# A change to a kernel

A Trainium2 kernel in Tile. Each change is traced through the code before it is run; then its result is given, and at the end why.

## The inputs

The reference program's inputs, by name, type and shape:

~~~text
x: float32 [4, 512, 256]
ctx_1024: float32 [4, 1024, 256]
mask_1x1xSxS2_ik0: int32 [1, 1, 512, 1024]
L0_attn_w_qkv: float32 [256, 3072]
L0_attn_w_o: float32 [1024, 256]
L0_attn_log_p: float32 [16, 1, 1]
L0_attn_log_a: float32 [16, 1, 1]
L0_attn_w1: float32 [32, 32]
L0_attn_b1: float32 [32]
L0_attn_w2: float32 [32, 16]
L0_attn_b2: float32 [16]
L0_xattn_Wq: float32 [256, 256]
L0_xattn_Wk: float32 [256, 256]
L0_xattn_Wv: float32 [256, 256]
L0_xattn_Wo: float32 [256, 256]
L0_xattn_bo: float32 [256]
L0_ffn_Wq: float32 [256, 512]
L0_ffn_Wk: float32 [256, 512]
L0_ffn_Ws: float32 [256, 40]
L0_ffn_Wd: float32 [256, 40]
L0_ffn_Wv: float32 [5, 256, 64]
L0_ffn_Wo: float32 [5, 64, 256]
L1_attn_W_qkv: float32 [768, 256]
L1_attn_W_o: float32 [256, 256]
L1_xattn_w_q: float32 [256, 256]
L1_xattn_b_q: float32 [256]
L1_xattn_w_k: float32 [256, 256]
L1_xattn_b_k: float32 [256]
L1_xattn_w_v: float32 [256, 256]
L1_xattn_b_v: float32 [256]
L1_xattn_w_o: float32 [256, 256]
L1_xattn_b_o: float32 [256]
L1_ffn_gate_w: float32 [32, 256]
L1_ffn_gate_bias: float32 [32]
L1_ffn_w_gate: float32 [32, 128, 256]
L1_ffn_w_up: float32 [32, 128, 256]
L1_ffn_w_down: float32 [32, 256, 128]
L1_ffn_sh_gate: float32 [256, 256]
L1_ffn_sh_up: float32 [256, 256]
L1_ffn_sh_down: float32 [256, 256]
~~~

## The kernel

This version passes the check below. Parts that the changes do not touch are left out, as marked.

~~~python
from contextlib import ExitStack
import numpy as np
import concourse.bass as bass
import concourse.tile as tile
from concourse import mybir
from concourse.masks import make_identity
F32 = mybir.dt.float32
BF16 = mybir.dt.bfloat16
I32 = mybir.dt.int32
AF = mybir.ActivationFunctionType
ALU = mybir.AluOpType
AX = mybir.AxisListType
PSUM = bass.MemoryType.PSUM
P = 128
B, S, D = 4, 512, 256
NT = B * S // P
TB = S // P
SC = 1024
H = 16
FH, FE, FD = 8, 5, 64
E, NX = 32, 34
EPS = 1e-5
BIG = -float(2 ** 30)
NEG = -1e30
class Ctx:
    pass
def t_(pool, shape, dtype, tag, bufs=None):
    return pool.tile(list(shape), dtype, name=tag, tag=tag, bufs=bufs)
def moments(k, work, b):
    nc = k.nc
    mv = t_(work, [P, TB, 2], F32, "ln_mv", 2)
    rstd = t_(work, [P, TB], F32, "ln_rstd", 2)
    def tile_(i):
        st = t_(work, [P, 6], F32, "ln_st", 2)
        nc.vector.bn_stats(out=st, in_=k.x[:, b * TB + i, :])
        nc.vector.bn_aggr(out=mv[:, i, :], in_=st)
    def root():
        nc.vector.tensor_scalar(rstd, mv[:, :, 1], EPS, None, ALU.add)
        nc.gpsimd.tensor_tensor(rstd, rstd, k.mhalf[:, 0:TB], ALU.pow)
    return mv, rstd, [lambda i=i: tile_(i) for i in range(TB)] + [root]
def normed(k, work, b, mv, rstd):
    xn = t_(work, [P, TB, D], F32, "ln_xn", 1)
    for i in range(TB):
        k.nc.vector.tensor_scalar(
            xn[:, i], k.x[:, b * TB + i, :], mv[:, i, 0:1], rstd[:, i : i + 1],
            ALU.subtract, ALU.mult,
        )
    return xn
def transposed(k, xn, xnT, i):
    tp = k.ps()
    for c in range(2):
        k.nc.tensor.transpose(tp[:, c * P : (c + 1) * P], xn[:, i, c * P : (c + 1) * P], k.ident)
    k.nc.scalar.copy(
        xnT[:, :, i * P : (i + 1) * P], tp[:, 0:256].rearrange("p (c t) -> p c t", c=2)
    )
def layernorm_T(k, work, b, xnT):
    mv, rstd, units = moments(k, work, b)
    for u in units:
        u()
    xn = normed(k, work, b, mv, rstd)
    for i in range(TB):
        transposed(k, xn, xnT, i)
def proj(k, out, lhsT, rhs, start=True, stop=True):
    for c in range(2):
        k.nc.tensor.matmul(
            out, lhsT=lhsT(c), rhs=rhs(c), start=start and c == 0, stop=stop and c == 1
        )
def add_to_x(k, tok, y):
    k.nc.vector.tensor_tensor(k.x[:, tok, :], k.x[:, tok, :], y, ALU.add)
def l0_attn(k, a):
    nc = k.nc
    with ExitStack() as ctx:
        wp = ctx.enter_context(k.tc.tile_pool(name="a0_w", bufs=1))
        work = ctx.enter_context(k.tc.tile_pool(name="a0_work", bufs=1))
        dp = ctx.enter_context(k.tc.tile_pool(name="a0_dram", bufs=1, space=bass.MemoryType.DRAM))
        hpp = ctx.enter_context(k.tc.tile_pool(name="a0_hp", bufs=1, space=PSUM))
        ring = ctx.enter_context(k.tc.tile_pool(name="a0_ring", bufs=6, space=PSUM))
# ... lines 78 to 107 left out
        xnTs, scr, sts, shifts, hds = {}, {}, {}, {}, {}
        def norm(b):
            xnTs[b] = t_(work, [P, 2, S], F32, "xnT", 1)
            layernorm_T(k, work, b, xnTs[b])
        def turned(b, side, g):
            w = t_(work, [P, 2, 2, P], F32, "wqk", 3)
            nc.sync.dma_start(out=w, in_=a["l0a_wqk"][:, side, g])
            xnT = xnTs[b]
            tc_ = t_(work, [P, 2, S], F32, "rope_c", 1)
            ts_ = t_(work, [P, 2, S], F32, "rope_s", 1)
            for half in range(2):
                ps = k.ps()
                proj(k, ps, lambda c: w[:, half, c, :], lambda c: xnT[:, c, :])
                nc.vector.tensor_tensor(tc_[:, half], ps, cs[:, 0, :], ALU.mult)
                nc.vector.tensor_tensor(ts_[:, half], ps, cs[:, 1, :], ALU.mult)
            nc.gpsimd.tensor_tensor(qk[:, side, 0, g, :], tc_[:, 0], ts_[:, 1], ALU.subtract)
            nc.gpsimd.tensor_tensor(qk[:, side, 1, g, :], tc_[:, 1], ts_[:, 0], ALU.add)
        def values(b, i, n):
            ps = k.ps()
            proj(
                k, ps, lambda c: xnTs[b][:, c, i * P : (i + 1) * P],
                lambda c: wv[:, c, n * 512 : (n + 1) * 512],
            )
            nc.scalar.copy(v[:, i, n * 512 : (n + 1) * 512], ps)
# ... lines 132 to 157 left out
        def fetch(b, ib):
            n = (ib + 1) * P
            of = scr.pop((b, ib)).rearrange("(q g i) h j -> q (i h) g j", q=4, g=4)
            sts[b, ib] = []
            for q in range(4):
                st = t_(work, [P, 4, S - P + P * (ib % 2)], F32, f"st{ib % 2}", 4)
                nc.sync.dma_start(out=st[:, :, :n], in_=of[q])
                sts[b, ib].append(st)
        def hidden(b, ib, g):
            n = ib * P + 8 * g + 8
            s = sts[b, ib][g // 4][:, g % 4, :]
            hp = t_(hpp, [P, 2, 512], F32, "hp")
            for half in range(2):
                rows = slice(half * 64, half * 64 + 64)
                nc.tensor.matmul(hp[:, half, :n], lhsT=w1s[rows], rhs=s[rows, :n], start=True, stop=True)
            hd = hds[b, ib, g] = t_(work, [P, 2, S], F32, "hd", 2)
            nc.vector.tensor_tensor(hd[:, :, :n], hp[:, :, :n], hk[:, :, S - n :], ALU.add)
            nc.scalar.activation(hd[:, :, :n], hd[:, :, :n], AF.Gelu)
            nc.gpsimd.tensor_tensor(s[:, :n], s[:, :n], kerm[:, S - n :], ALU.add)
# ... lines 177 to 192 left out
        def softmax(b, ib, half):
            shift = shifts.pop((b, ib, half))
            den = t_(work, [P, 8], F32, "den", 2)
            for j in range(8):
                g = half * 8 + j
                n = ib * P + 8 * g + 8
                s = sts[b, ib][g // 4][:, g % 4, :]
                nc.scalar.activation(
                    s[:, :n], s[:, :n], AF.Exp, bias=shift[:, j : j + 1], accum_out=den[:, j : j + 1]
                )
                if g < 15:
                    nc.gpsimd.memset(s[:, n : (ib + 1) * P], 0.0)
            nc.vector.reciprocal(den, den)
            for j in range(8):
                g = half * 8 + j
                n = ib * P + 8 * g + 8
                s = sts[b, ib][g // 4][:, g % 4, :]
                nc.gpsimd.tensor_scalar(s[:, :n], s[:, :n], den[:, j : j + 1], None, ALU.mult)
# ... lines 211 to 236 left out
                        lhsT=v[:, jb, h * 64 : h * 64 + 64], rhs=pj[:, h, :], start=True, stop=True,
                    )
            if jb == 0:
                nc.scalar.copy(oT, op)
            else:
                nc.vector.tensor_tensor(oT, op, oT, ALU.add)
        def rows(b, ib):
            oT = oTs.pop((b, ib))
            sts.pop((b, ib))
            y = k.ps()
            for c in range(8):
                nc.tensor.matmul(
                    y[:, :D], lhsT=oT[:, c, :], rhs=wo[:, c, :], start=c == 0, stop=c == 7
                )
            add_to_x(k, b * TB + ib, y[:, :D])
        def begin_list(b):
            out = [(1.5, lambda: norm(b))]
            return out + [(3.6, lambda s=s, g=g: turned(b, s, g)) for g in range(4) for s in range(2)]
        def value_list(b):
            return [(1.8, lambda i=i, n=n: values(b, i, n)) for i in range(TB) for n in range(2)]
        def score_list(b, ib):
            ng = (4, 2, 1, 1)[ib]
            return [
                (0.45 * (ib + 1) * ng, lambda g=g: scores(b, ib, g, ng)) for g in range(0, 4, ng)
            ]
        def output_list(b, ib, hf):
            out = []
            for jb in range(ib + 1):
                out += [(1.5, lambda jb=jb: turn(b, ib, hf, jb)), (1.5, lambda jb=jb: output(b, ib, hf, jb))]
            for i in range(1, len(out) - 1, 2):
                out[i], out[i + 1] = out[i + 1], out[i]
            if hf:
                out.append((3.5, lambda: rows(b, ib)))
            return out
        with k.tc.manual_schedule(
            engines={mybir.EngineType.PE, mybir.EngineType.Activation}
        ):
            for _, f in begin_list(0) + score_list(0, 0) + score_list(0, 1) + value_list(0):
                f()
            fetch(0, 0)
            first, free, last = [], [], None
            for t, (b, ib) in enumerate(blocks):
                if t + 2 < len(blocks):
                    nb, ni = blocks[t + 2]
                    if ni == 0:
                        free += begin_list(nb)
                    free += score_list(nb, ni)
                fetched = t + 1 == len(blocks)
                gap = 2.6 + 8 * (0.35 + 0.13 * (ib + 1))
                before, due = None, 0.0
                for g in range(16):
                    hidden(b, ib, g)
                    if g == 1 and last:
                        softmax(*last, 1)
                    if g == 9:
                        softmax(b, ib, 0)
                    if g == 4 and last:
                        first += output_list(*last, 1)
                        if ib == 0:
                            first += value_list(b)
                    if g == 5:
                        before = len(first)
                    if g == 13:
                        first += output_list(b, ib, 0)
                    rest = sum(x for x, _ in first + free)
                    if g < 4 and last:
                        rest += 3.0 * blocks[t - 1][1] + 6.5 + 14.0 * (ib == 0)
                    if g < 13:
                        rest += 3.0 * (ib + 1)
                    share = max(1.0, (rest - 14.0 - (0, 2, 1)[(g < 4) + (g < 12)] * 7.0) / (16 - g))
                    due = min(due, 0.0) + (share + 6.0 if g in (3, 11) else share)
                    while due > 0.0 and (free or first):
                        x, f = first.pop(0) if first else free.pop(0)
                        if before:
                            before -= 1
                        f()
                        due -= x
                    if g == 12:
                        while before:
                            first.pop(0)[1]()
                            before -= 1
                    if before == 0 and not fetched:
                        fetch(*blocks[t + 1])
                        fetched = True
                    if g:
                        refined(b, ib, g - 1)
                refined(b, ib, 15)
                last = (b, ib)
            softmax(*last, 1)
            for _, f in first + free + output_list(*last, 1):
                f()
NORM = 2 * TB + 2
class Part:
    def __init__(self, prep, nk, y_rows, causal=False, masked=None):
        self.prep, self.nk, self.y_rows, self.causal, self.masked = prep, nk, y_rows, causal, masked
def heads16(k, work, parts, first, more=()):
    nc = k.nc
    ng = 4 * len(parts)
    part = lambda g: parts[min(g, ng - 1) // 4]
    size = lambda g: part(g).nk // P
    plain = not any(p.causal or p.masked for p in parts)
    late = 1 if plain else 2
    start = [0]
    for g in range(ng):
        start.append(start[-1] + size(g))
    seq = [(g, s) for g in range(ng) for s in range(size(g))]
    total = len(seq)
    slots, pos, ptr = [], {}, 0
    for t in range(total):
        lead = size(seq[min(t + 3, total - 1)][0]) + 2
        while ptr < min(t + lead, total):
            slots.append((None, ptr))
            ptr += 1
        pos[t] = len(slots)
        slots.append((t, ptr if ptr < total else None))
        ptr += ptr < total
    at_first = {u: i for i, (_, u) in enumerate(slots) if u is not None}
    def slot(t):
        return pos[0] + t if t < 0 else pos[t] if t < total else pos[total - 1] + t - total + 1
    batch, mx, q2s, pts, avs, uns, ons, oTs = {}, {}, {}, {}, {}, {}, {}, {}
    def on_pe(g, h):
        return part(g).masked is not None and h >= 2
    def step(t, u, heads):
        pa, pb = {}, {}
        if t:
            g, kb = t
            this = part(g)
            kT, c = batch[g // 4][1], g % 4
            q0 = kb * P if this.causal else 0
            w = S - q0
            if t not in pts:
                pts[t] = t_(work, [P, 4, 512], F32, "pT", 3)
            pT = pts[t]
        if u:
            ug, s = u
            other = part(ug)
            nh = other.nk // 512
            uqT, ukT = batch[ug // 4][:2]
            uc = ug % 4
            qb, kh = ((1, 0, 3, 2)[s], 0) if other.causal else divmod(s, nh)
            uw = (qb + 1) * P if other.causal else 512
            if ug not in mx:
                mx[ug] = t_(work, [P, TB, nh, 4], F32, f"mx{nh}", 3)
        for h in heads:
            if t:
                pa[h] = k.ps()
            if u:
                pb[(h + 2) % 4] = k.ps()
        for h in heads:
            if t:
                rows = slice(h * 32, h * 32 + 32)
                nc.tensor.matmul(
                    pa[h][:, :w], lhsT=kT[rows, c, kb * P : (kb + 1) * P], rhs=q2s[g][rows, q0:],
                    start=True, stop=not on_pe(g, h), tile_position=(h * 32, 0),
                )
            if u:
                r = (h + 2) % 4
                rows = slice(r * 32, r * 32 + 32)
                nc.tensor.matmul(
                    pb[r][:, :uw], lhsT=uqT[rows, uc, qb * P : (qb + 1) * P],
                    rhs=ukT[rows, uc, kh * 512 : kh * 512 + uw],
                    start=True, stop=True, tile_position=(r * 32, 0),
                )
        for h in pa:
            if on_pe(g, h):
                nc.tensor.matmul(
                    pa[h], lhsT=k.identb, rhs=this.masked["mask_kT"][:, kb, :], start=False,
                    stop=True,
                )
        for h in pa:
            nc.scalar.activation(pT[:, h, :w], pa[h][:, :w], AF.Exp)
        if t and this.causal:
            block = pT[:, heads[0] : heads[-1] + 1, 0:P]
            nc.gpsimd.affine_select(
                out=block, in_=block, compare_op=ALU.is_ge, fill=0.0, base=0,
                pattern=[[0, len(heads)], [1, P]], channel_multiplier=-1,
            )
        if t and this.masked and heads[-1] == 3:
            nc.vector.tensor_tensor(
                pT[:, 0:2], pT[:, 0:2],
                this.masked["keep_kT"][:, kb, :].unsqueeze(1).to_broadcast([P, 2, 512]), ALU.min,
            )
        for r in pb:
# ... lines 420 to 428 left out
            nc.vector.tensor_tensor_reduce(
                out=junk[:, :uw], in0=pb[r][:, :uw], in1=mask,
                scale=1.0, scalar=-3.0e38, op0=ALU.add, op1=ALU.max, accum_out=to,
            )
    def lowest(g):
        m = mx.pop(g)
        if part(g).nk > 512:
            m2 = t_(work, [P, TB, 4], F32, "m2", 2)
            nc.vector.tensor_tensor(m2, m[:, :, 0, :], m[:, :, 1, :], ALU.max)
        else:
            m2 = m[:, :, 0, :]
        nc.vector.tensor_scalar(k.m4[g % 2][:, :, :, 16], m2, -1.0, None, ALU.mult)
    def fold(g):
        tp = k.ps()
        for qb in range(TB):
            nc.tensor.transpose(
                tp[:, qb * P : (qb + 1) * P], k.m4[g % 2][:, qb].rearrange("p h e -> p (h e)"),
                k.ident,
            )
        q2s[g] = t_(work, [P, S], F32, "q2", 2)
        nc.vector.tensor_tensor(q2s[g], tp, batch[g // 4][0][:, g % 4, :], ALU.add)
    def output(g, kb):
        v, c = batch[g // 4][2], g % 4
        nkb = size(g)
        q0 = kb * P if part(g).causal else 0
        pT = pts.pop((g, kb))
        if kb == 0:
            avs[g] = t_(k.avp, [P, 512], F32, "av")
        for h in range(4):
            nc.tensor.matmul(
                avs[g][h * 32 : h * 32 + 32, q0:],
                lhsT=v[:, kb, (c * 4 + h) * 32 : (c * 4 + h) * 32 + 32],
                rhs=pT[:, h, : S - q0], start=kb == 0, stop=kb == nkb - 1,
                tile_position=(0, h * 32),
            )
        if kb == nkb - 1:
            uns[g] = t_(work, [P, 512], F32, "un", 1)
            nc.scalar.copy(uns[g], avs.pop(g))
    def divide(g):
        un = uns.pop(g)
        tp = k.ps()
        for qb in range(TB):
            nc.tensor.transpose(tp[:, qb * P : (qb + 1) * P], un[:, qb * P : (qb + 1) * P], k.ident)
        tp = tp.rearrange("p (q h e) -> p q h e", q=TB, h=4)
        rec = t_(work, [P, TB, 4, 1], F32, "rec", 2)
        nc.vector.reciprocal(rec, tp[:, :, :, 16:17])
        if g % 2 == 0:
            ons[g // 2] = t_(work, [P, TB, 8, 16], F32, "on", 1)
        nc.vector.tensor_tensor(
            ons[g // 2][:, :, g % 2 * 4 : g % 2 * 4 + 4, :], tp[:, :, :, 0:16],
            rec.to_broadcast([P, TB, 4, 16]), ALU.mult,
        )
    def turn(g):
        b, c = g // 4, g % 4 // 2
        on = ons.pop(g // 2)
        tp = k.ps()
        for qb in range(TB):
            nc.tensor.transpose(
                tp[:, qb * P : (qb + 1) * P], on[:, qb].rearrange("p h e -> p (h e)"), k.ident
            )
        if c == 0:
            oTs[b] = t_(work, [P, 2, S], F32, "oT", 1)
        nc.scalar.copy(oTs[b][:, c, :], tp)
    def rows(j, i):
        parts[j].y_rows(i, oTs[j][:, :, i * P : (i + 1) * P])
    todo = {}
    def at(i, f, *x):
        todo.setdefault(i, []).append((f, x))
    def begin(j):
        qT, kT, v, units = parts[j].prep()
        batch[j] = qT, kT, v
        return units
    ET = mybir.EngineType
    with k.tc.manual_schedule(engines={ET.PE, ET.DVE, ET.Pool, ET.SP}):
        units = begin(0)
        for u in units[:first]:
            u()
        units = units[first:]
        for i, u in enumerate(units):
            at(i * (pos[0] - 2) // len(units), u)
        for g in range(ng):
            end = slot(start[g + 1] + late)
            at(slot(start[g] - 3), lowest, g)
            at(slot(start[g] - 2), fold, g)
            at(end, divide, g)
            if g % 2:
                at(end + 1, turn, g)
            if g % 4 == 3:
                for i in range(TB):
                    at(end + 2 + i // (1 if size(g) > 4 else 2), rows, g // 4, i)
        for j in range(1, len(parts)):
            i0 = at_first[start[4 * j - 4]] + 1
            i1 = slot(start[4 * j - 4]) + 1
            i2 = at_first[start[4 * j]] - (4 if parts[j].causal else 2)
            def divide_up(j=j, i0=i0, i1=i1, i2=i2):
                units = begin(j)
                for i, u in enumerate(units[:NORM]):
                    at(i0 + i * (i1 - i0) // NORM, u)
                for i, u in enumerate(units[NORM:]):
                    at(i1 + i * (i2 - i1) // (len(units) - NORM), u)
            at(i0 - 1, divide_up)
        for i, u in enumerate(more):
            at(pos[0] + 2 + i * (total - size(0)) // len(more), u)
        for i in range(len(slots) + late + 6):
            t, u = slots[i] if i < len(slots) else (None, None)
            this = seq[t] if t is not None else None
            ahead = seq[u] if u is not None else None
            both = this and ahead
            if this or ahead:
                step(this, ahead, (0, 1) if both else (0, 1, 2, 3))
            done = t - late if t is not None else i - len(slots) + total - late
            if (t is not None or i >= len(slots)) and 0 <= done < total:
                output(*seq[done])
            if both:
                step(this, ahead, (2, 3))
            for f, x in todo.pop(i, ()):
                f(*x)
def pools16(k, ctx, name):
    wp = ctx.enter_context(k.tc.tile_pool(name=name + "_w", bufs=1))
    work = ctx.enter_context(k.tc.tile_pool(name=name + "_work", bufs=1))
    ring = ctx.enter_context(k.tc.tile_pool(name=name + "_ring", bufs=7, space=PSUM))
    k.avp = ctx.enter_context(k.tc.tile_pool(name=name + "_av", bufs=1, space=PSUM))
    k.ps = lambda: t_(ring, [P, 512], F32, "ps")
    return wp, work
def padded(k, wp, nk, a):
    nc = k.nc
    k.m4, bufs = [], []
    for i in range(2):
        k.m4.append(t_(wp, [P, TB, 4, 32], F32, f"m4_{i}"))
        bufs.append((
            t_(wp, [P, 4, S], F32, f"qT{i}"), t_(wp, [P, 4, nk], F32, f"kT{i}"),
            t_(wp, [P, nk // P, 512], F32, f"v{i}"),
        ))
    def preset(i, lo=0, hi=nk):
        qT, kT, v = bufs[i]
        ve = v[:, lo // P : hi // P].rearrange("p b (h e) -> p (b h) e", e=32)
        if i == lo == 0:
            for m4 in k.m4:
                nc.gpsimd.memset(m4, 0.0)
        nc.gpsimd.memset(kT[:, :, lo:hi], 0.0)
        for h in range(4):
            r = h * 32 + 16
            nc.sync.dma_start(out=kT[r : r + 1, :, lo:hi], in_=a["ones"][:, :, lo:hi])
        if lo == 0:
            nc.gpsimd.memset(qT, 0.0)
        nc.gpsimd.memset(ve[:, :, 17:32], 0.0)
        nc.gpsimd.memset(ve[:, :, 16:17], 1.0)
    return bufs, preset
def spread(k, to, of, rows=((0, 0, 16),), eng=None):
    to = to.rearrange("p (c j) n -> p j c n", j=2)
    for h in range(8):
        for a, b, n in rows:
            r = h % 4 * 32 + a
            (eng or k.nc.sync).dma_start(
                out=to[r : r + n, h // 4], in_=of[h * 16 + b : h * 16 + b + n]
            )
def pools(k, ctx, name):
    wp = ctx.enter_context(k.tc.tile_pool(name=name + "_w", bufs=1))
    work = ctx.enter_context(k.tc.tile_pool(name=name + "_work", bufs=1))
    k.big = ctx.enter_context(k.tc.tile_pool(name=name + "_big", bufs=2, space=PSUM))
    k.small = ctx.enter_context(k.tc.tile_pool(name=name + "_small", bufs=2, space=PSUM))
    k.ps = lambda: t_(k.small, [P, 512], F32, "small")
    return wp, work
def load(k, wp, a, name, dtype=F32, eng=None, tag=None):
    w = t_(wp, a[name].shape, dtype, tag or name)
    (eng or k.nc.sync).dma_start(out=w, in_=a[name])
    return w
def l0_xattn(k, a):
    with ExitStack() as ctx:
        wp, work = pools16(k, ctx, "l0x")
        bufs, preset = padded(k, wp, SC, a)
        k.masked, more = masks(k, work, a)
        parts = cross(k, a, "l0x_", wp, work, bufs, preset)
        heads16(k, work, parts, 23, more=more)
def l1_heads(k, a):
    with ExitStack() as ctx:
        wp, work = pools16(k, ctx, "l1")
        bufs, preset = padded(k, wp, SC, a)
        parts = causal(k, a, wp, work, bufs, preset)
        parts += cross(k, a, "l1x_", wp, work, bufs, None, k.masked)
        heads16(k, work, parts, 19)
def cross(k, a, pre, wp, work, bufs, preset, masked=None):
    nc = k.nc
    if True:
        rest = {}
        def fetch(*names):
            for n in names:
                if n == "keep_kT":
                    of = t_(wp, [P, 2560], F32, "held").bitcast(BF16)[:, : SC // P * S]
                    rest[n] = of.rearrange("p (b q) -> p b q", b=SC // P)
                else:
                    rest[n] = t_(wp, masked[n].shape, masked[n].dtype, n)
                nc.sync.dma_start(out=rest[n], in_=masked[n])
        def later():
            for n in ("wk", "wq", "bqk", "wo", "bo", "wv") + ("bv",) * (masked is not None):
                rest[n] = load(k, wp, a, pre + n, tag="l1_wv" if masked and n == "wv" else None)
            if masked:
                fetch("scale", "mask_q")
            else:
                rest["scale"] = t_(wp, [P, S], F32, "scale")
                nc.gpsimd.memset(rest["scale"], 0.25)
        def bias():
            wo = rest["wo"]
            bvb = t_(work, [P, 2, P], F32, "un", 1)
            nc.vector.tensor_copy(bvb, rest["bv"].unsqueeze(2).to_broadcast([P, 2, P]))
            ps = k.ps()
            proj(k, ps[:, :D], lambda c: bvb[:, c, :], lambda c: wo[:, c, :])
            nc.vector.tensor_tensor(rest["bo"], ps[:, :D], rest["bo"], ALU.add)
        def prep(b):
            cT = t_(work, [P, 2, SC], F32, "cT", 1)
            nc.sync.dma_start(out=cT, in_=a["ctxT"][:, b])
            if b == 0:
                later()
            xnT = t_(work, [P, 2, S], F32, "xnT", 1)
            qT, kT, v = bufs[b % 2]
            xs = {}
            mv, rstd, stats = moments(k, work, b)
            def norm():
                if b == 0 and masked:
                    bias()
                xs[0] = normed(k, work, b, mv, rstd)
                xb = k.x[:, b * TB : (b + 1) * TB, :]
                nc.gpsimd.tensor_tensor(xb, xb, rest["bo"].unsqueeze(1).to_broadcast([P, TB, D]), ALU.add)
            def keys(c, n):
                if n == c == 0:
                    xs["k"] = t_(work, [P, 2, SC], F32, "stage", 1)
                cols = slice(n * 256, (n + 1) * 256)
                ps = k.ps()
                proj(
                    k, ps[:, :256], lambda i: rest["wk"][:, i, c * P : (c + 1) * P],
                    lambda i: cT[:, i, cols],
                )
                nc.scalar.activation(
                    xs["k"][:, c, cols], ps[:, :256], AF.Identity, bias=rest["bqk"][:, 2 + c : 3 + c]
                )
                if c and n == SC // 256 - 1:
                    spread(k, kT, xs["k"])
            def values(kb):
                ps = k.ps()
                proj(
                    k, ps[:, :D], lambda i: cT[:, i, kb * P : (kb + 1) * P], lambda i: rest["wv"][:, i, :]
                )
                nc.scalar.copy(
                    v[:, kb, :].rearrange("p (h e) -> p h e", e=32)[:, :, 0:16],
                    ps[:, :D].rearrange("p (h e) -> p h e", e=16),
                )
            def queries(c, n):
                if n == c == 0:
                    xs["q"] = t_(work, [P, 2, S], F32, "stage", 1)
                cols = slice(n * 256, (n + 1) * 256)
                ps = k.ps()
                proj(
                    k, ps[:, :256], lambda i: rest["wq"][:, i, c * P : (c + 1) * P],
                    lambda i: xnT[:, i, cols],
                )
                nc.vector.scalar_tensor_tensor(
                    xs["q"][:, c, cols], ps[:, :256], rest["bqk"][:, c : c + 1], rest["scale"][:, cols],
                    ALU.add, ALU.mult,
                )
                if c and n:
                    spread(k, qT, xs["q"])
                    if masked and b == 0:
                        fetch("mask_kT", "keep_kT")
            turns = [norm] + [lambda i=i: transposed(k, xs[0], xnT, i) for i in range(TB)]
            presets = [lambda: preset(b)] * (b < 2 and preset is not None)
            ks = [lambda c=c, n=n: keys(c, n) for c in range(2) for n in range(SC // 256)]
            if b or masked:
                units = stats + turns + presets + ks
            else:
                units = stats + presets + ks + turns
            units += [lambda c=c, n=n: queries(c, n) for c in range(2) for n in range(2)]
            units += [lambda kb=kb: values(kb) for kb in range(SC // P)]
            return qT, kT, v, units
        def y_rows(b, i, oT):
            y = k.ps()
            proj(k, y[:, :D], lambda c: oT[:, c, :], lambda c: rest["wo"][:, c, :])
            add_to_x(k, b * TB + i, y[:, :D])
        return [
            Part(
                lambda b=b: prep(b), SC, lambda i, oT, b=b: y_rows(b, i, oT),
                masked=rest if masked else None,
            )
            for b in range(B)
        ]
def masks(k, work, a):
    nc = k.nc
    mask_q = t_(k.dp, [P, TB, SC], BF16, "mask_q")
    mask_kT = t_(k.dp, [P, SC // P, S], BF16, "mask_kT")
    keep_kT = t_(k.dp, [P, SC // P, S], BF16, "keep_kT")
    scale = t_(k.dp, [P, S], F32, "scale")
    zero_kT = t_(work, [P, SC // P, S], BF16, "zero_kT", 1)
    big = t_(work, [P, 1, S], BF16, "big", 1)
    held = {}
    def load_(name, i):
        held["mi", i] = t_(work, [P, SC], I32, "mi", 2)
        of = a[name][:, i, :] if name == "mask_q" else a[name][:, 2 * i : 2 * i + 2, :]
        nc.sync.dma_start(out=held["mi", i], in_=of)
    def zeros_q(i):
        m = held["m", i] = t_(work, [P, SC], BF16, "mb", 3)
        nc.gpsimd.tensor_scalar(m, held["mi", i], 0.0, None, ALU.is_equal)
    def none(i):
        n = held["n", i] = t_(work, [P, 1], F32, "none", 2)
        nc.vector.tensor_reduce(n, held["m", i], AX.X, ALU.min)
        nc.vector.tensor_scalar(n, n, -BIG, BIG, ALU.mult, ALU.add)
    def big_q(i):
        nc.gpsimd.tensor_scalar(held["m", i], held["m", i], held["n", i], None, ALU.mult)
    def store_q(i):
        nc.sync.dma_start(out=mask_q[:, i, :], in_=held["m", i])
    def zeros_k(i):
        nc.gpsimd.tensor_scalar(
            zero_kT[:, 2 * i : 2 * i + 2, :].rearrange("p a b -> p (a b)"), held["mi", i], 0.0,
            None, ALU.is_equal,
        )
    def scales():
        ones = t_(work, [P, P], BF16, "ones", 1)
        nc.vector.memset(ones, 1.0)
        ps = k.ps()
        for i in range(SC // P):
            nc.tensor.matmul(
                ps, lhsT=ones, rhs=zero_kT[:, i, :], start=i == 0, stop=i == SC // P - 1
            )
        sc = held["sc"] = t_(work, [P, S], F32, "sc", 1)
        nc.vector.tensor_scalar(sc, ps, SC - 0.5, 0.25, ALU.is_lt, ALU.mult)
        nc.vector.tensor_scalar(big[:, 0, :], sc, 4.0 * BIG, None, ALU.mult)
    def big_k(i):
        m, u = held["m", i], held["u", i] = [t_(work, [P, 2, S], BF16, "mb", 3) for _ in range(2)]
        nc.gpsimd.tensor_tensor(
            m, zero_kT[:, 2 * i : 2 * i + 2, :], big.to_broadcast([P, 2, S]), ALU.mult
        )
        nc.gpsimd.tensor_scalar(u, m, -0.5, 3.0e38, ALU.is_ge, ALU.mult)
    def store_k(i):
        nc.sync.dma_start(out=mask_kT[:, 2 * i : 2 * i + 2, :], in_=held["m", i])
        nc.sync.dma_start(out=keep_kT[:, 2 * i : 2 * i + 2, :], in_=held["u", i])
    units = []
    for i in range(TB):
        units += [lambda i=i: load_("mask_q", i), lambda i=i: zeros_q(i), lambda i=i: none(i)]
        units += [lambda i=i: big_q(i), lambda i=i: store_q(i)]
    for i in range(TB):
        units += [lambda i=i: load_("mask_kT", i), lambda i=i: zeros_k(i)]
    units += [scales, lambda: nc.sync.dma_start(out=scale, in_=held["sc"])]
    for i in range(TB):
        units += [lambda i=i: big_k(i), lambda i=i: store_k(i)]
    return dict(scale=scale, mask_q=mask_q, mask_kT=mask_kT, keep_kT=keep_kT), units
def causal(k, a, wp, work, bufs, preset):
    nc = k.nc
    if True:
        wv = load(k, wp, a, "l1a_wv", tag="l1_wv")
        wo = load(k, wp, a, "l1a_wo")
        both = t_(wp, [P, 2560], F32, "held")
        wqk = both[:, :1024].rearrange("p (i s n) -> p i s n", i=2, s=2)
        tab = both[:, 1024:].rearrange("p (i n) -> p i n", i=3)
        nc.sync.dma_start(out=wqk, in_=a["l1a_wqk"])
        nc.sync.dma_start(out=tab, in_=a["l1a_tab"])
        def prep(b):
            xnT = t_(work, [P, 2, S], F32, "xnT", 1)
            qT, kT, v = bufs[b % 2]
            xs = {}
            mv, rstd, stats = moments(k, work, b)
            def norm():
                xs[0] = normed(k, work, b, mv, rstd)
            def turned(side, half):
                if half == 0:
                    xs["s", side] = t_(work, [P, 2, 2, S], F32, ("stage", "cT")[side], 1)
                st = xs["s", side]
                ps = k.ps()
                proj(
                    k, ps, lambda i: wqk[:, i, side, half * P : (half + 1) * P],
                    lambda i: xnT[:, i, :],
                )
                for own, n in (0, 0), (1, 1 + half):
                    nc.vector.scalar_tensor_tensor(
                        st[:, own, half ^ own], ps, (0.25, 1.0)[side], tab[:, n], ALU.mult, ALU.mult
                    )
            def store(side):
                st = xs["s", side]
                way = xs["w", side] = t_(k.dp, [4, 2, 8, 4, S], F32, "way", 4)
                for half in range(2):
                    nc.gpsimd.tensor_tensor(st[:, 0, half], st[:, 0, half], st[:, 1, half], ALU.add)
                    nc.sync.dma_start(
                        out=way[:, half].rearrange("j i g n -> j (i g) n"), in_=st[:, 0, half]
                    )
            def fetch(side):
                for j in range(4):
                    nc.sync.dma_start(
                        out=(qT, kT)[side][j * 32 : j * 32 + 16, :, 0:S],
                        in_=xs["w", side][j].rearrange("h i g n -> (h i) g n"),
                    )
            def values(i):
                ps = k.ps()
                proj(
                    k, ps[:, :D], lambda c: xnT[:, c, i * P : (i + 1) * P], lambda c: wv[:, c, :]
                )
                nc.scalar.copy(
                    v[:, i, :].rearrange("p (h e) -> p h e", e=32)[:, :, 0:16],
                    ps[:, :D].rearrange("p (h e) -> p h e", e=16),
                )
            units = stats + [norm]
            units += [lambda: preset(b, 0, S)] * (b < 2)
            units += [lambda i=i: transposed(k, xs[0], xnT, i) for i in range(TB)]
            for side in range(2):
                units += [lambda s=side, c=c: turned(s, c) for c in range(2)]
                units += [lambda s=side: store(s)]
            units += [lambda s=side: fetch(s) for side in range(2)]
            units += [lambda i=i: values(i) for i in range(TB)]
            units += [lambda: preset(b, S, SC)] * (b < 2)
            return qT, kT, v, units
        def y_rows(b, i, oT):
            y = k.ps()
            proj(k, y[:, :D], lambda c: oT[:, c, :], lambda c: wo[:, c, :])
            add_to_x(k, b * TB + i, y[:, :D])
        return [
            Part(lambda b=b: prep(b), S, lambda i, oT, b=b: y_rows(b, i, oT), causal=True)
            for b in range(B)
        ]
def top2(k, work, g):
    nc = k.nc
    n = g.shape[1]
    shape = [P, n, FE, FE]
    this, other = g.unsqueeze(3).to_broadcast(shape), g.unsqueeze(2).to_broadcast(shape)
    beats = t_(work, shape, F32, "beats", 2)
    nc.vector.tensor_tensor(beats, other, this, ALU.is_gt)
    ties = t_(work, shape, F32, "ties", 2)
    nc.vector.tensor_tensor(ties, other, this, ALU.is_equal)
    before = k.before5.rearrange("p (a b) -> p a b", a=FE).unsqueeze(1).to_broadcast(shape)
    nc.gpsimd.tensor_tensor(ties, ties, before, ALU.mult)
    nc.gpsimd.tensor_tensor(beats, beats, ties, ALU.add)
    m = t_(work, [P, n, FE], F32, "top2", 2)
    nc.vector.tensor_reduce(m, beats, AX.X, ALU.add)
    nc.vector.tensor_scalar(m, m, 1.5, None, ALU.is_lt)
    return m
def l0_ffn(k, a):
    nc = k.nc
    with ExitStack() as ctx:
        wp, work = pools16(k, ctx, "l0f")
        wqk, wg, wo = (load(k, wp, a, "l0f_" + n) for n in ("wqk", "wg", "wo"))
        k.before5 = load(k, wp, a, "before5")
        batch, prs, dens, pts, avs, uns, os_, zs, zts = ({} for _ in range(9))
        def prep(b):
            xnT = t_(work, [P, 2, S], F32, "xnT", 2)
            qT = t_(work, [P, 4, S], F32, "qT", 2)
            kT = t_(work, [P, 4, S], F32, "kT", 2)
            v = t_(work, [P, TB, FH * FD], F32, "v", 2)
            lg = t_(work, [P, TB * 16, FE], F32, "lg", 2)
            xv = t_(work, [P, TB, FE * FD], F32, "xv", 1)
            sg = t_(work, [P, TB, FH, FE], F32, "sg", 1)
            sel = t_(work, [P, TB * 16, FE], F32, "sel", 2)
            batch[b] = qT, kT, v, sel
            def gates(i):
                ps = k.ps()
                proj(
                    k, ps[:, :400], lambda c: xnT[:, c, i * P : (i + 1) * P], lambda c: wg[:, c, :]
                )
                nc.scalar.copy(
                    lg[:, i * 16 : (i + 1) * 16, :], ps[:, :80].rearrange("p (h e) -> p h e", e=FE)
                )
                nc.scalar.copy(xv[:, i, :], ps[:, 80:400])
            def select():
                nc.scalar.activation(
                    sg.rearrange("p i h e -> p i (h e)"),
                    lg.rearrange("p (i h) e -> p i (h e)", i=TB)[:, :, :40], AF.Sigmoid,
                )
                nc.gpsimd.tensor_copy(sel, top2(k, work, lg))
                nc.gpsimd.tensor_tensor(
                    sg.rearrange("p i h e -> p i (h e)"), sg.rearrange("p i h e -> p i (h e)"),
                    sel.rearrange("p (i h) e -> p i (h e)", i=TB)[:, :, :40], ALU.mult,
                )
            def values(i):
                t = t_(work, [P, FE, FH, FD], F32, "mix", 3)
                for e in range(FE):
                    nc.gpsimd.tensor_tensor(
                        t[:, e],
                        xv[:, i, e * FD : (e + 1) * FD].unsqueeze(1).to_broadcast([P, FH, FD]),
                        sg[:, i, :, e : e + 1].to_broadcast([P, FH, FD]), ALU.mult,
                    )
                nc.gpsimd.tensor_tensor(t[:, 0:2], t[:, 0:2], t[:, 2:4], ALU.add)
                nc.vector.tensor_tensor(t[:, 0], t[:, 0], t[:, 1], ALU.add)
                nc.vector.tensor_tensor(
                    v[:, i, :].rearrange("p (h d) -> p h d", h=FH), t[:, 0], t[:, 4], ALU.add
                )
            def gate():
                for i in range(TB):
                    gates(i)
                select()
                for i in range(TB):
                    values(i)
            def heads(c, side):
                ps = k.ps()
                proj(k, ps, lambda i: wqk[:, i, side, c * P : (c + 1) * P], lambda i: xnT[:, i, :])
                if side == 0:
                    nc.scalar.mul(qT[:, c, :], ps, 0.125)
                else:
                    nc.vector.tensor_copy(kT[:, c, :], ps)
            units = [lambda: layernorm_T(k, work, b, xnT), gate]
            return units + [lambda c=c, s=s: heads(c, s) for c in range(4) for s in range(2)]
        def scores(t, c):
# ... lines 924 to 957 left out
        def output(t, c):
# ... lines 959 to 971 left out
            if c == 3:
                uns[t] = t_(work, [P, 512], F32, "un", 2)
                nc.scalar.copy(uns[t], avs.pop(t))
        def divide(t):
            b, i = divmod(t, TB)
            m = batch[b][3][:, i * 16 + FH : i * 16 + 16, :]
            un = uns.pop(t)
            tp = k.ps()
            for c in range(4):
                nc.tensor.transpose(tp[:, c * P : (c + 1) * P], un[:, c * P : (c + 1) * P], k.ident)
            rec = t_(work, [P, FH, 1], F32, "rec", 2)
            nc.vector.reciprocal(rec[:, :, 0], dens.pop(t))
# ... lines 984 to 998 left out
        def experts(t):
            z = zs.pop(t)
            tp = k.ps()
            for c in range(3):
                n = min(P, FE * FD - c * P)
                nc.tensor.transpose(tp[:n, c * P : (c + 1) * P], z[:, c * P : c * P + n], k.ident)
            zT = zts[t] = t_(work, [P, 3, P], F32, "zT", 2)
            nc.scalar.copy(zT[:, 0:2, :], tp[:, :256].rearrange("p (c t) -> p c t", c=2))
            nc.scalar.copy(zT[:64, 2, :], tp[:64, 256:384])
        def rows(t):
            zT = zts.pop(t)
            y = k.ps()
            for c in range(3):
                n = min(P, FE * FD - c * P)
                nc.tensor.matmul(
                    y[:, :D], lhsT=zT[:n, c, :], rhs=wo[:n, c, :], start=c == 0, stop=c == 2
                )
            add_to_x(k, t, y[:, :D])
        todo = {}
        def at(s, f, *x):
            todo.setdefault(s, []).append((f, x))
# ... lines 1020 to 1028 left out
                def spread(b=b):
                    for i, f in enumerate(prep(b)):
                        at((b - 1) * 16 + 6 + i, f)
# ... lines 1032 to 1044 left out
def l1_ffn(k, a, out):
    nc = k.nc
    ET = mybir.EngineType
    with ExitStack() as ctx:
        wp, work = pools(k, ctx, "l1f")
        accp = ctx.enter_context(k.tc.tile_pool(name="l1f_acc", bufs=1, space=PSUM))
        dp = ctx.enter_context(k.tc.tile_pool(name="l1f_dram", bufs=1, space=bass.MemoryType.DRAM))
        comb = t_(dp, [B, E, S], F32, "comb")
        w = {}
        def fetch(e):
            w[e] = t_(wp, [P, 768], F32, f"w{e}")
            nc.sync.dma_start(out=w[e], in_=a["l1f_w"][e])
        experts = list(range(E, NX)) + list(range(E))
        slots = [(b, e) for b in range(B) for e in experts]
        xnTs, accs, gus, cbs, yTs = {}, {}, {}, {}, {}
        def norm_units(b):
            xnT = xnTs[b] = t_(work, [P, 2, S], F32, "xnT", 2)
            mv, rstd, units = moments(k, work, b)
            xs = {}
            def norm():
                xs[0] = normed(k, work, b, mv, rstd)
            units.append(norm)
            return units + [lambda i=i: transposed(k, xs[0], xnT, i) for i in range(TB)]
        def spread(s):
            b, e = slots[s]
            if e < E:
                cb = cbs[s] = t_(work, [P, S], F32, "cb", 4)
                nc.sync.dma_start(out=cb, in_=comb[b, e : e + 1, :].to_broadcast([P, S]))
        def gate_up(s):
            b, e = slots[s]
            ps = t_(k.big, [P, 2, 512], F32, "big")
            for n in range(2):
                proj(
                    k, ps[:, n, :], lambda c: w[e][:, n * 256 + c * P : n * 256 + c * P + P],
                    lambda c: xnTs[b][:, c, :],
                )
            si = t_(work, [P, 512], F32, "silu", 2)
            nc.scalar.activation(si, ps[:, 0, :], AF.Silu)
            g = gus[s] = t_(work, [P, 512], F32, "gu", 3)
            nc.vector.tensor_tensor(g, ps[:, 1, :], si, ALU.mult)
        def weigh(s):
            if s in cbs:
                nc.gpsimd.tensor_tensor(gus[s], gus[s], cbs.pop(s), ALU.mult)
# ... lines 1088 to 1101 left out
        def y_rows(b, i):
            tp = k.ps()
            for n in range(2):
                nc.tensor.transpose(
                    tp[:, n * P : (n + 1) * P], yTs[b][:, n, i * P : (i + 1) * P], k.ident
                )
            add_to_x(k, b * TB + i, tp[:, :D])
            if i % 2:
                rows = slice(b * TB + i - 1, b * TB + i + 1)
                nc.sync.dma_start(out=out[:, rows], in_=k.x[:, rows])
# ... lines 1112 to 1149 left out
def router(k, work, b, xnT, gw, gb, before8, comb):
    nc = k.nc
    G = 8
    held = {}
    def tile_(name, shape):
        held[name] = t_(work, shape, F32, "r_" + name, 1)
        return held[name]
    def scores():
        ps = k.ps()
        for t in range(TB):
            proj(
                k, ps[:, t * E : (t + 1) * E], lambda c: xnT[:, c, t * P : (t + 1) * P],
                lambda c: gw[:, c, :],
            )
        sc = tile_("sc", [P, TB, E])
        nc.scalar.activation(sc.rearrange("p t e -> p (t e)"), ps[:, : TB * E], AF.Sigmoid)
    def biased():
        sb = tile_("sb", [P, TB, E])
        nc.vector.tensor_tensor(sb, held["sc"], gb.unsqueeze(1).to_broadcast([P, TB, E]), ALU.add)
        held["s4"] = sb.rearrange("p t (g x) -> p (t g) x", x=4)
    def halves():
        s4 = held["s4"]
        nc.vector.tensor_tensor(tile_("hi", [P, TB * G, 2]), s4[:, :, 0:2], s4[:, :, 2:4], ALU.max)
        nc.vector.tensor_tensor(tile_("lo", [P, TB * G, 2]), s4[:, :, 0:2], s4[:, :, 2:4], ALU.min)
    def first():
        hi = held["hi"]
        nc.vector.tensor_tensor(tile_("first", [P, TB * G]), hi[:, :, 0], hi[:, :, 1], ALU.max)
        nc.vector.tensor_tensor(tile_("second", [P, TB * G]), hi[:, :, 0], hi[:, :, 1], ALU.min)
    def second():
        lo, sec = held["lo"], held["second"]
        l1 = tile_("l1", [P, TB * G])
        nc.vector.tensor_tensor(l1, lo[:, :, 0], lo[:, :, 1], ALU.max)
        nc.vector.tensor_tensor(sec, sec, l1, ALU.max)
    def groups():
        gs = tile_("gs", [P, TB, G])
        nc.vector.tensor_tensor(
            gs.rearrange("p t g -> p (t g)"), held["first"], held["second"], ALU.add
        )
    shape = [P, TB, G, G]
    def sides():
        gs = held["gs"]
        return gs.unsqueeze(2).to_broadcast(shape), gs.unsqueeze(3).to_broadcast(shape)
    def beats():
        nc.vector.tensor_tensor(tile_("beats", shape), *sides(), ALU.is_gt)
    def ties():
        nc.vector.tensor_tensor(tile_("ties", shape), *sides(), ALU.is_equal)
    def ties_before():
        before = before8.rearrange("p (a b) -> p a b", a=G).unsqueeze(1).to_broadcast(shape)
        nc.vector.tensor_tensor(held["ties"], held["ties"], before, ALU.mult)
    def beaten():
        nc.vector.tensor_tensor(held["beats"], held["beats"], held["ties"], ALU.add)
    def taken():
        gm = tile_("gm", [P, TB * G, 1])
        nc.vector.tensor_reduce(
            gm[:, :, 0], held["beats"].rearrange("p t a b -> p (t a) b"), AX.X, ALU.add
        )
        nc.vector.tensor_scalar(gm, gm, 3.5, None, ALU.is_lt)
    def masked():
        s4 = held["s4"]
        nc.vector.tensor_tensor(s4, s4, held["gm"].to_broadcast([P, TB * G, 4]), ALU.mult)
    def eight(t):
        if t == 0:
            tile_("rest", [P, TB, E])
        m8 = t_(work, [P, 8], F32, "r_m8", 2)
        nc.vector.max(m8, held["sb"][:, t, :])
        nc.vector.match_replace(
            out=held["rest"][:, t, :], in_to_replace=m8, in_values=held["sb"][:, t, :],
            imm_value=NEG,
        )
    def chosen():
        nc.vector.tensor_tensor(held["rest"], held["rest"], held["sb"], ALU.not_equal)
        nc.vector.tensor_tensor(held["rest"], held["rest"], held["sc"], ALU.mult)
    def total():
        tot = tile_("tot", [P, TB, 1])
        nc.vector.tensor_reduce(tot[:, :, 0], held["rest"], AX.X, ALU.add)
        nc.vector.tensor_scalar(tot, tot, 1e-20, None, ALU.add)
        nc.vector.reciprocal(tot, tot)
    def shares():
        rest = held["rest"]
        nc.vector.tensor_tensor(rest, rest, held["tot"].to_broadcast([P, TB, E]), ALU.mult)
        nc.vector.tensor_scalar(rest, rest, 2.5, None, ALU.mult)
    def turned():
        tp = k.ps()
        for i in range(TB):
            nc.tensor.transpose(tp[:E, i * P : (i + 1) * P], held["rest"][:, i, :], k.ident)
        cT = tile_("cT", [E, S])
        nc.scalar.copy(cT, tp[:E, :])
        nc.sync.dma_start(out=comb[b], in_=cT)
# ... lines 1238 to 1241 left out
def middle(k, a):
    with k.tc.tile_pool(name="masks", bufs=1, space=bass.MemoryType.DRAM) as k.dp:
        l0_xattn(k, a)
        l0_ffn(k, a)
        l1_heads(k, a)
LAYERS = [l0_attn, middle]
def body(tc, a, out, upto=99):
# ... lines 1249 to 1251 left out
    with ExitStack() as ctx:
        const = ctx.enter_context(tc.tile_pool(name="const", bufs=1))
# ... lines 1254 to 1276 left out
def block_diag(w, n):
    r, c = w.shape
    out = np.zeros((n * r, n * c), w.dtype)
    for i in range(n):
        out[i * r : i * r + r, i * c : i * c + c] = w
    return out
def chunks(w):
    return w.reshape(-1, P, w.shape[-1]).transpose(1, 0, 2)
def lay_out(i):
# ... lines 1286 to 1294 left out
    a["l0a_cs"] = np.stack([np.tile(np.cos(ang).T, (4, 1)), np.tile(np.sin(ang).T, (4, 1))], 1)
# ... lines 1296 to 1299 left out
    a["l0a_b1"] = np.tile(i["L0_attn_b1"], 4)[:, None]
    a["l0a_pab"] = np.stack(
        [np.tile(i[n].reshape(-1), 8) for n in ("L0_attn_log_p", "L0_attn_log_a", "L0_attn_b2")], 1
# ... lines 1303 to 1314 left out
    for pre, (name, bq, bk, bo) in pads.items():
# ... lines 1316 to 1318 left out
        a[pre + "bo"] = np.tile(bo[None], (P, 1))
# ... lines 1320 to 1332 left out
    tab = np.tile(np.repeat(np.stack([cos, sin, -sin], 1), 4, 0), (4, 1, 1))
# ... lines 1334 to 1341 left out
    a["before5"] = np.tile(np.tril(np.ones((FE, FE), f), -1).reshape(1, -1), (P, 1))
    a["l1f_gw"] = chunks(i["L1_ffn_gate_w"].T)
    a["l1f_gb"] = np.tile(i["L1_ffn_gate_bias"][None], (P, 1))
    a["l1f_before8"] = np.tile(np.tril(np.ones((8, 8), f), -1).reshape(1, -1), (P, 1))
# ... lines 1346 to 1354 left out
def build(nc, arrays, upto=99):
    a = {
        n: nc.dram_tensor(f"in_{n}", v.shape, mybir.dt.from_np(v.dtype), kind="ExternalInput").ap()
        for n, v in arrays.items()
    }
    out = nc.dram_tensor("out_0", (P, NT, D), F32, kind="ExternalOutput").ap()
    with tile.TileContext(nc) as tc:
        body(tc, a, out, upto)
def kernel(**inputs):
    import concourse.bacc as bacc
    from concourse.bass_utils import run_bass_kernel_spmd
    arrays = lay_out({n: np.asarray(v) for n, v in inputs.items()})
    nc = bacc.Bacc("TRN2", target_bir_lowering=False, num_devices=1)
    build(nc, arrays)
    r = run_bass_kernel_spmd(nc, [{f"in_{n}": v for n, v in arrays.items()}], core_ids=[0])
    y = np.asarray(r.results[0]["out_0"])
    return y.transpose(1, 0, 2).reshape(B, S, D)
~~~

## The check

Each version is built for the chip and then run in the instruction-level simulator with its race detector on. The run must end, and the outputs must be finite and agree with the reference within bounds. A version can fail by a data race, a semaphore race, a deadlock, NaN or inf, wrong values, a read of memory that it has not written, or a refusal by the build. The simulator fills memory that was never written with NaN and refuses most reads of bytes that still belong to an earlier tile. Tile gives a tile its slot at its first write; tiles of one tag take their slots in the order in which the code first writes them, while other ready work may be reordered; a deadlock over slots is found when the kernel is built.

## Change 1, to the kernel above

~~~diff
--- before.py
+++ after.py
@@ -325,7 +325,7 @@
             softmax(*last, 1)
             for _, f in first + free + output_list(*last, 1):
                 f()
-NORM = 2 * TB + 2
+NORM = 2 * TB + 3
 class Part:
     def __init__(self, prep, nk, y_rows, causal=False, masked=None):
         self.prep, self.nk, self.y_rows, self.causal, self.masked = prep, nk, y_rows, causal, masked
@@ -517,7 +517,7 @@
                 for i in range(TB):
                     at(end + 2 + i // (1 if size(g) > 4 else 2), rows, g // 4, i)
         for j in range(1, len(parts)):
-            i0 = at_first[start[4 * j - 4]] + 1
+            i0 = at_first[start[4 * j - 4]] + 1 if j > 1 else pos[0] - 1
             i1 = slot(start[4 * j - 4]) + 1
             i2 = at_first[start[4 * j]] - (4 if parts[j].causal else 2)
             def divide_up(j=j, i0=i0, i1=i1, i2=i2):
@@ -599,14 +599,14 @@
         bufs, preset = padded(k, wp, SC, a)
         k.masked, more = masks(k, work, a)
         parts = cross(k, a, "l0x_", wp, work, bufs, preset)
-        heads16(k, work, parts, 23, more=more)
+        heads16(k, work, parts, 24, more=more)
 def l1_heads(k, a):
     with ExitStack() as ctx:
         wp, work = pools16(k, ctx, "l1")
         bufs, preset = padded(k, wp, SC, a)
         parts = causal(k, a, wp, work, bufs, preset)
         parts += cross(k, a, "l1x_", wp, work, bufs, None, k.masked)
-        heads16(k, work, parts, 19)
+        heads16(k, work, parts, 20)
 def cross(k, a, pre, wp, work, bufs, preset, masked=None):
     nc = k.nc
     if True:
@@ -629,7 +629,7 @@
                 nc.gpsimd.memset(rest["scale"], 0.25)
         def bias():
             wo = rest["wo"]
-            bvb = t_(work, [P, 2, P], F32, "un", 1)
+            bvb = t_(work, [P, 2, P], F32, "bvb", 1)
             nc.vector.tensor_copy(bvb, rest["bv"].unsqueeze(2).to_broadcast([P, 2, P]))
             ps = k.ps()
             proj(k, ps[:, :D], lambda c: bvb[:, c, :], lambda c: wo[:, c, :])
@@ -689,7 +689,7 @@
                     spread(k, qT, xs["q"])
                     if masked and b == 0:
                         fetch("mask_kT", "keep_kT")
-            turns = [norm] + [lambda i=i: transposed(k, xs[0], xnT, i) for i in range(TB)]
+            turns = [norm, lambda: None] + [lambda i=i: transposed(k, xs[0], xnT, i) for i in range(TB)]
             presets = [lambda: preset(b)] * (b < 2 and preset is not None)
             ks = [lambda c=c, n=n: keys(c, n) for c in range(2) for n in range(SC // 256)]
             if b or masked:
@@ -822,7 +822,7 @@
                     v[:, i, :].rearrange("p (h e) -> p h e", e=32)[:, :, 0:16],
                     ps[:, :D].rearrange("p (h e) -> p h e", e=16),
                 )
-            units = stats + [norm]
+            units = stats + [norm, lambda: None]
             units += [lambda: preset(b, 0, S)] * (b < 2)
             units += [lambda i=i: transposed(k, xs[0], xnT, i) for i in range(TB)]
             for side in range(2):
~~~

### Trace

1. The hunks, in order.
 - `NORM` goes from 2*TB+2 = 10 to 11.
 - `i0` for `j == 1` goes from `at_first[0] + 1` to `pos[0] - 1`; this touches slot indices only.
 - `first` goes from 23 to 24 in `l0_xattn`, and from 19 to 20 in `l1_heads`.
 - `bvb` leaves tag "un" for a new tag "bvb" in the `work` pool: [P, 2, P] F32, one slot, 1024 bytes per partition.
 - `cross` gets a no-op unit after `norm` in `turns`.
 - `causal` gets the same no-op after `norm`.

2. `NORM` against the lists. `moments` returns TB + 1 = 5 units. In `cross` with `b or masked`, the head of the list is 5 stats, then `turns` = norm, no-op and 4 transposes, which is 6. Together that is 11, the new `NORM`. In `causal` for b >= 2 the head is 5 + 2 + 4 = 11. For b = 1 a preset sits between, so the head is 12 and the last transpose falls into `units[NORM:]` at index 0, placed at `i1`. Is it still ahead of `turned`? `turned(0, 0)` has index 1 of the remainder, so it is at the same slot or later and is appended after it. Order holds.

3. `first`. For `l0_xattn` part 0 the list is `stats + presets + ks + turns` = 5 + 1 + 8 + 6 = 20, then 4 queries: 24. For `l1_heads` part 0 it is 5 + 2 + 1 + 4 + two sides of 3 + 2 fetches: 20. Both calls therefore still finish queries and keys before the slot loop. The remaining units are 8 `values` in the first case, and 4 `values` plus the second preset in the other.

4. The new `i0`, by hand for `l0_xattn`. `size` is 8, so at t = 0 `lead` is 10, ten (None, u) slots are appended and `pos[0]` = 10. For j = 1, `i0` = 9 and `i1` = slot(0) + 1 = 11, and `divide_up` is at slot 8.
 - Its units land at 9 + i*2//11: units 0 to 5 (four statistics, root, norm) at slot 9, units 6 to 10 (no-op, four transposes) at slot 10.
 - Could an entry be added to a slot already popped? `todo.pop(i, ())` takes the list of slot 8, and `divide_up` adds only to 9 and later. The old form ran at slot 0 and added from 1. No unit is lost.
 - The remainder runs from `i1` = 11 towards `i2` = `at_first[32] - 2`, and the start of that interval has not moved.

5. The same for `l1_heads`. Causal `size` is 4, `lead` is 6 and `pos[0]` = 6. `i0` = 5, `i1` = 7, and `divide_up` is at slot 4. Units land at 5 and 6, the twelfth at 7. Part 0's five remaining units sit at i*4//5 = 0, 0, 1, 2, 3. A middle part, j = 2, keeps `at_first[start[4]] + 1`, and the last, j = 7, keeps its form too; only the divisor is 11 rather than 10.

6. Does the later `prep(1)` break a one-slot tag? In `l0_xattn`, `cT` has one slot and `prep(1)` issues its DMA at slot 8. The readers of the earlier `cT` are `keys(0)`, in the first 24 units, and `values(0..7)`, at i*8//8 = 0 to 7. All of them are now written in the code ahead of that DMA, so SP's wait is on matmuls already queued. Before, the DMA stood in front of seven of them. `xnT` of batch 1 is first written at slot 10, after `queries` of batch 0. In `l1_heads`, `values(0)` reads the old `xnT` at slots 0 to 2 and the new one is written from slot 6. `ln_xn` of batch 0 was consumed before the loop. No wait cycle arises here.

7. Neighbours on the in-order queues. At slot `pos[0]-3` comes `lowest(0)`, at `pos[0]-2` `fold(0)`. DVE then takes bn_stats, bn_aggr, the EPS add and `normed`; Pool takes the pow and, in `cross`, the `bo` add. These wait on `k.x` of batch 1, on constants and on `rest["bo"]`, loaded in `later()`. The four transposes at `pos[0]` (in `l1_heads` the last of them at `pos[0] + 1`) take "ps" tiles from a ring of 7, each freed by a scalar copy into `xnT`. Scalar is not among the manual engines, but each copy depends only on its transposes and on `xnT`'s release, which precedes it. The masks in `more` start at `pos[0] + 2`, after the moved units, and share no tile with them.

8. `bvb` under its own tag. Who writes it first? `nc.vector.tensor_copy(bvb, ...)` fills all [P, 2, P] from `rest["bv"]`, loaded by `later()` because `masked` is set. `proj` then reads both halves. The operands are SBUF tiles for DVE and TensorE, legal as before. Losing the "un" slot removes one wait on `divide`'s transposes and adds no reader. `bias` runs once, from norm of part 4, so one slot suffices.

9. Space in `l1_heads`, in bytes per partition.
 - `wp`: m4 4096, qT 16384, kT 32768, v 32768, wv 2048, wo 2048, held 10240, taking the weights as [P, 2, 256]; then wk, wq, wo 6144, bo 1024, bqk and bv about 64, scale 2048, mask_q 8192, mask_kT 8192. Sum 126016.
 - `work`: statistics 192, xn 4096, xnT 4096, stage 8192, cT 8192, pT 24576, mx 576, m2 128, q2 4096, un 2048, on 2048, rec 128, oT 4096, bvb 1024. Sum 63488.
 - `k.x` 16384 and the two identities about 768.

 The printed total is 206656. The Trainium skill puts usable SBUF at about 208 KiB per partition, so about 6,200 remain. `junk` and the `mask` operand are in the omitted lines of `step`, and the other constants in those of `body`, so the total cannot be closed. Two F32 `junk` slots and one 512-column F32 table would take 6144 of them, with next to nothing left for small constants; anything wider would not fit. That is a real risk, not a shown failure.

10. The other pass through `cross`: `l0_xattn` has `masked=None`, so the new tag does not exist there. Its `work` pool does not grow.

11. Weighing. The counts 11, 24 and 20 agree with the lists, the moved `i0` only delays `prep(1)` past the readers of `cT` and `xnT`, and no unit goes to a popped slot. The riskiest new access is the `cT` DMA of batch 1 at slot `pos[0]-2`, closed by `at(i * (pos[0] - 2) // len(units), u)`, which puts its old readers before it. What stays open is 1024 bytes in a nearly full SBUF, where a build refusal would be the first failure met. The printed lines do not show an overflow, so a pass is expected, with that reserve.

Verdict before the run: it passes the check (chance of passing: 69 in 100).

### Result

The version passed the check. It also gave the right result on a Trainium2 chip.

## Why change 1 passed

A near version deadlocked:

~~~text
DeadlockException: Deadlock detected!
Tile un_19381 (needed by I-19382, InstTensorCopy from kernel.py::633) is waiting for a slot of tag 'un' (without tag= or offset=, a tile's tag is its name) of pool 'l1_work' (bufs=1); all of that tag's slots are held by un_19361.
If the tiles on a line above must be live at the same time, raise bufs= for their tag or give some of them another tag.
  line 1368, in kernel: build(nc, arrays)
  line 1361, in build: with tile.TileContext(nc) as tc:
~~~

From that version to this one:

~~~diff
--- before.py
+++ after.py
@@ -630,5 +630,5 @@
         def bias():
             wo = rest["wo"]
-            bvb = t_(work, [P, 2, P], F32, "un", 1)
+            bvb = t_(work, [P, 2, P], F32, "bvb", 1)
             nc.vector.tensor_copy(bvb, rest["bv"].unsqueeze(2).to_broadcast([P, 2, P]))
             ps = k.ps()
~~~

The easiest break is `bias()`, which runs inside `norm` of part 4 of `l1_heads`. There `start[12]` is 48, so `i0` = 49 and `i1` = 55. `norm` is unit 5. With `NORM` = 10 it fell at 49 + 30//10 = 52; with 11 it falls at 49 + 30//11 = 51.

Slot 51 holds t = 45 and `late` is 2, so `output(10, 3)` runs there first and `nc.scalar.copy(uns[g], avs.pop(g))` fills the only "un" slot. `divide(10)`, which reads it, is at slot 52.

In the near version `bvb` has tag "un", so its `tensor_copy` waits for that slot. The release needs the transposes of `divide(10)`, which stand on the manually ordered PE behind `bias`'s own `proj`, and that needs `bvb`. The message names the waiting InstTensorCopy and the held slot of 'un' in `l1_work`. It does not name `g` or the PE half, so `output(10, 3)` as holder is likely.

The tag "bvb" removes the wait. In the earlier kernel slot 52 protected the sharing: `divide(10)` was registered there before `divide_up` added `norm`. The rule comes from the message and the code's `manual_schedule`.

The trace in hindsight. The trace reached the pass without finding what holds it up. Step 8 saw that the new tag "removes one wait on `divide`'s transposes" but did not ask whether that wait could now close a cycle. Step 5 noted the divisor 11 and never computed part 4, where `norm` moves from slot 52 to 51.

Step 11 is false in "The riskiest new access is the `cT` DMA of batch 1": the near run shows it is the `bvb` write at slot 51, closed by the tag "bvb".

Other recounts hold: 11, 24, 20, and 206656 with about 6,200 left. Step 9 rested on left-out lines of `step` and `body`; the result settles that space suffices.

To carry over. When a change shifts a unit's slot in a manually ordered schedule, recompute the slot for every part and check that no one-slot tag it writes is then held by a tile whose last reader comes later on an engine the unit itself blocks.
